# A change to a kernel

A Trainium2 kernel in raw Bass. Each change is traced through the code before it is run; then its result is given, and at the end why.

## The inputs

From the reference program:

~~~python
kernel_name = 'mk_decoder_postln_d2_seqx_r4_f9ab96'
~~~

The reference program's inputs, by name, type and shape:

~~~text
x: float32 [32, 256, 256]
ctx_1024: float32 [32, 256, 256]
mask_BxS2_bf1: bool [32, 256]
L0_attn_Wq: float32 [256, 1024]
L0_attn_bq: float32 [1024]
L0_attn_Wk: float32 [256, 1024]
L0_attn_bk: float32 [1024]
L0_attn_Wv: float32 [256, 1024]
L0_attn_bv: float32 [1024]
L0_attn_Wo: float32 [1024, 256]
L0_attn_bo: float32 [256]
L0_xattn_igate_w: float32 [8, 768]
L0_xattn_igate_b: float32 [8]
L0_xattn_fgate_w: float32 [8, 768]
L0_xattn_fgate_b: float32 [8]
L0_xattn_out_w: float32 [256]
L0_ffn_w_gate: float32 [1024, 256]
L0_ffn_w_up: float32 [1024, 256]
L0_ffn_w_down: float32 [256, 1024]
L1_attn_norm_w: float32 [256]
L1_attn_norm_b: float32 [256]
L1_attn_in_w: float32 [256, 1024]
L1_attn_in_b: float32 [1024]
L1_attn_conv_w: float32 [512, 4]
L1_attn_conv_b: float32 [512]
L1_attn_bc_w: float32 [512, 32]
L1_attn_bc_b: float32 [32]
L1_attn_dtr_w: float32 [512, 16]
L1_attn_dtr_b: float32 [16]
L1_attn_dt_w: float32 [16, 512]
L1_attn_dt_b: float32 [512]
L1_attn_out_w: float32 [512, 256]
L1_attn_out_b: float32 [256]
L1_xattn_Wq: float32 [256, 256]
L1_xattn_bq: float32 [256]
L1_xattn_Wkv: float32 [256, 512]
L1_xattn_bkv: float32 [512]
L1_xattn_Wp: float32 [256, 256]
L1_xattn_bp: float32 [256]
L1_ffn_weight: float32 [256, 256]
~~~

## The kernel

This version passes the check below. Parts that the changes do not touch are left out, as marked.

~~~python
from contextlib import ExitStack
import numpy as np
import concourse.bass as bass
from concourse import mybir
B, S, D = 32, 256, 256
P = 128
TB, KC = S // P, D // P
SLOTS = 2
TURNS = B // SLOTS
AH, AD = 16, 64
POOL = 4
INNER = AH * AD
# ... lines 13 to 18 stand in the diff
NS = 16
TAPS = 4
DT_MIN, DT_MAX = 0.001, 0.1
DECAY_SPAN = 68.0
XH, XD = 16, 16
QPIECES, KPIECES = (0, 0, 1, 0, 2, 1), (0, 1, 0, 2, 0, 1)
SK = len(QPIECES) * XD + 1
HB = P // XD
EPS = 1e-5
MAGIC = 1.5 * 2.0 ** 23
# ... lines 29 to 35 stand in the diff
    ident = np.eye(P, dtype=f)
    pool = np.zeros((P, TB, POOL), f)
    pool[:, :, 0] = tok == 0
    for c in range(1, POOL):
        pool[:, :, c] = ((tok > 64 * (c - 1)) & (tok <= 64 * c)) / 64.0
# ... lines 41 to 47 stand in the diff
    row = 0
    for n in range(NS):
        rate = float(f(DT_MAX)) * (n + 1)
        for tokens in np.array_split(np.arange(S), int(np.ceil(rate * S / DECAY_SPAN))):
# ... lines 52 to 56 left out
            if len(after):
                decu[row, tokens], decc[row, after] = np.exp(rate * (tokens - end)), np.exp(rate * (end - after))
                rep[[n, NS + n], [0, 1], row] = 1.0
                row += 1
# ... lines 61 to 67 stand in the diff
    ALU, ACT, AX = mybir.AluOpType, mybir.ActivationFunctionType, mybir.AxisListType
    MUL, ADD, SUB, MAX, MIN = ALU.mult, ALU.add, ALU.subtract, ALU.max, ALU.min
    V, T, G, A = nc.vector, nc.tensor, nc.gpsimd, nc.scalar
# ... lines 71 to 74 left out
    with ctx:
        ctx.enter_context(nc.allow_non_contiguous_dma(reason="small vectors of the prologue"))
        def sb(name, shape, dt=f32):
            return ctx.enter_context(nc.sbuf_tensor(name, shape, dt))
        def sem(name):
            return ctx.enter_context(nc.semaphore(name))
        PS = ctx.enter_context(nc.psum_tensor("PS", [P, 8, 512], f32))
        ident = sb("ident", [P, P])
        identb = sb("identb", [P, P], bf16)
        amask = sb("amask", [P, TB * HC])
# ... lines 85 to 90 stand in the diff
        mhalf = sb("mhalf", [P, 16])
        ones8 = sb("ones8", [MH, S])
# ... lines 93 to 96 left out
        hw_b = sb("hw_b", [P, D])
# ... lines 98 to 150 left out
        with ExitStack() as early:
            def tmp(name, shape, dt=f32):
                return early.enter_context(nc.sbuf_tensor(name, shape, dt))
# ... lines 154 to 194 left out
            def _(sp):
                sp.wait_ge(tiles_set, 1)
                def load(dst, src):
                    loads[0] += 1
                    sp.dma_start(dst, src).then_inc(w_loaded, 16)
# ... lines 200 to 209 left out
                for t, n in ((bqT, "L0_attn_bq"), (bkT, "L0_attn_bk"), (bvT, "L0_attn_bv"), (inb, "L1_attn_in_b"),
                             (cb, "L1_attn_conv_b"), (dtb, "L1_attn_dt_b")):
                    load(t[:], a[n].rearrange("(k p) -> p k", p=P))
# ... lines 213 to 218 stand in the diff
                             (hw_b, "L0_xattn_out_w")):
                    load(t[:], row(n))
                load(bv_b[:], row("L1_xattn_bkv", D))
# ... lines 222 to 340 left out
            def _(act):
# ... lines 342 to 370 left out
                for r in range(IC):
                    act.wait_ge(vals_made, r + 1)
                    at = 1 + 2 * (r % 2)
                    A.activation(valsT[:, 2 * r:2 * r + 2, :], PS[:, at:at + 2, 0:D], ACT.Copy).then_inc(vals_kept, 1)
                for n in range(3):
                    for half in range(2):
                        act.wait_ge(tern_turned, 2 * n + half + 1)
                        at = 2048 * (1 + half)
# ... lines 379 to 386 left out
            def _(dve):
                count = [0]
                def link(ins):
                    count[0] += 1
                    ins.then_inc(pro_dve, 1)
                    dve.wait_ge(pro_dve, count[0])
# ... lines 393 to 414 left out
                for n in range(3):
                    dve.wait_ge(raw_loaded, 16 * (n + 1))
                    V.tensor_reduce(wsum[:, n:n + 1], wraw[:], axis=AX.X, op=ADD,
                                    apply_absolute_value=True).then_inc(mean_summed, 1)
# ... lines 419 to 425 left out
                    V.tensor_tensor(wtb[:], wt1, wraw[:], SUB).then_inc(tern_made, 1)
                    dve.wait_ge(tern_made, n + 1)
        def pair(name, shape, dt=f32):
            return [sb(f"{name}{s}", shape, dt) for s in range(SLOTS)]
        xin = pair("xin", [P, TB, D])
# ... lines 431 to 441 stand in the diff
        stats = pair("stats", [P, TB, 6])
        mv = pair("mv", [P, TB, 2])
        rstd = pair("rstd", [P, TB])
        small = pair("small", [P, 8, TB])
        arena = [sb(f"arena{s}", [P, ARENA]) for s in range(SLOTS)]
        def carve(s, at, *dims):
            n = int(np.prod(dims))
            flat = arena[s][:, at:at + n]
            if len(dims) == 1:
                return flat
            names = " ".join("abcd"[:len(dims)])
            return flat.rearrange(f"p ({names}) -> p {names}", **dict(zip("abcd", dims)))
# ... lines 454 to 457 left out
        FA = [carve(s, 256, S) for s in range(SLOTS)]
        LF = [carve(s, 512, S) for s in range(SLOTS)]
# ... lines 460 to 475 stand in the diff
        TH = [carve(s, 1024, FI) for s in range(SLOTS)]
        P2 = [carve(s, 2048, TB, FI) for s in range(SLOTS)]
# ... lines 478 to 495 left out
        def half(s, at, n):
            return carve(s, at, n // 2).bitcast(bf16)
        QK = [carve(s, 0, 2, KC * S) for s in range(SLOTS)]
        QKH = [half(s, 1024, 2 * KC * S).rearrange("p (o n) -> p o n", o=2) for s in range(SLOTS)]
        QKR = [carve(s, 1536, 2, KC * S) for s in range(SLOTS)]
        QKM = [half(s, 2560, 2 * KC * S).rearrange("p (o n) -> p o n", o=2) for s in range(SLOTS)]
# ... lines 502 to 514 stand in the diff
            return [sem(n) for n in names]
        x_in = [sem(f"x_in{s}") for s in range(SLOTS)]
# ... lines 517 to 556 stand in the diff
            eng.wait_ge(what, i * SLOTS + (s + 1))
        def nth(eng, what, i, per_turn, n):
            eng.wait_ge(what, i * per_turn + n)
        def settled(eng):
            eng.sem_inc(passed, 1)
# ... lines 562 to 572 left out
        XLOADS, CLOADS = 4 * 16, 2 * 16
# ... lines 574 to 611 left out
        def _(g):
            with g.Fori(0, TURNS) as i:
                def pow_half(s, k):
                    nth(g, ln_var, i, LNS * SLOTS, SLOTS * k + s + 1)
                    G.tensor_tensor(rstd[s][:], rstd[s][:], mhalf[:, 0:TB], ALU.pow).then_inc(ln_rstd, 1)
# ... lines 617 to 619 left out
                    last.then_inc(x_added, 1)
                for s in PAIR:
# ... lines 622 to 646 stand in the diff
                    pow_half(s, 2)
                for s in PAIR:
# ... lines 649 to 657 left out
                with g.If(branch(g, i)):
                    for s in PAIR:
# ... lines 660 to 662 left out
                        G.affine_select(out=diag, in_=diag, compare_op=ALU.is_ge, fill=0.0, base=0,
                                        pattern=[[0, 2], [1, P]], channel_multiplier=-1).then_inc(ss_masked, 1)
# ... lines 665 to 671 left out
                for s in PAIR:
                    g.wait_ge(c_in[s], i * CLOADS + CLOADS)
# ... lines 674 to 678 left out
                    G.tensor_scalar(STK[s][1][SK - 1:SK], mrow[s][:].unsqueeze(1).broadcast_to([1, XH, S]),
                                    -NEG, NEG, MUL, ADD).then_inc(mask_placed, 1)
                once(g, mask_placed, i, SLOTS - 1)
                for s in PAIR:
                    pow_half(s, 5)
                for s in PAIR:
# ... lines 685 to 691 stand in the diff
                    count[0] += 1
                    ins.then_inc(act_chain, 1)
                    act.wait_ge(act_chain, i * K_ACT + count[0])
                def keep(dst, ps, made, kept, s, n=1):
                    once(act, made, i, s)
                    A.activation(dst, ps, ACT.Copy).then_inc(kept, 1)
# ... lines 698 to 703 left out
                for s in PAIR:
                    once(act, sc_less_max, i, s)
                    A.activation(SC[s], SC[s], ACT.Exp).then_inc(sc_exp, 1)
# ... lines 707 to 710 left out
                for s in PAIR:
# ... lines 712 to 714 left out
                    A.activation(LF[s][0:MH], FA[s][0:MH], ACT.Ln, bias=1.0).then_inc(logsig, 1)
                for s in PAIR:
                    once(act, gm_turned, i, s)
                    ps = bank(s, 1)[:, 256:256 + 4 * MH].rearrange("p (g t h) -> p g t h", g=2, t=TB)
                    A.activation(GT[s], ps, ACT.Copy)
                    A.activation(EM[s], ps[:, 1], ACT.Exp, scale=-1.0).then_inc(em_made, 1)
                for s in PAIR:
                    once(act, em_made, i, s)
                    for r in range(4):
                        nth(act, rm_cast, i, 4 * SLOTS, 4 * s + r + 1)
                        for u in range(2):
                            h = 2 * r + u
                            ps = bank(s, 2 + r % 2)[:, u * S:(u + 1) * S]
                            A.activation(DC[s][:, h, 0:S], ps, ACT.Exp, scale=-1.0, bias=GT[s][:, 0, 0, h:h + 1])
# ... lines 729 to 734 stand in the diff
                                 ACT.Copy).then_inc(q_kept, 1)
                for tb in range(TB):
                    for s in PAIR:
                        nth(act, gu_made, i, TB * SLOTS, SLOTS * tb + s + 1)
                        A.activation(TH[s], bank(s, 0, 2), ACT.Tanh, scale=small[s][:, 2, tb:tb + 1]).then_inc(th_made, 1)
                for s in PAIR:
                    once(act, p2_scaled, i, s)
                    for tb in range(TB):
                        last = A.activation(P2[s][:, tb, :], P2[s][:, tb, :], ACT.Copy, bias=MAGIC,
                                            scale=small[s][:, 5, tb:tb + 1])
                    last.then_inc(p2_shifted, 1)
                for tb in range(TB):
                    for s in PAIR:
                        nth(act, r_turned, i, TB * SLOTS, SLOTS * tb + s + 1)
                        A.activation(RT16[s][:, :, tb * P:(tb + 1) * P],
                                     bank(s, tb).bitcast(bf16).rearrange("p (q n) -> p q n", q=FC),
                                     ACT.Copy).then_inc(r_kept, 1)
                for s in PAIR:
                    once(act, n_turned, i, s)
                    for kc in range(KC):
                        last = A.activation(xT[s][:, kc, :], bank(s, 0)[:, kc * S:(kc + 1) * S], ACT.Identity,
                                            scale=nwb[:, 0, kc:kc + 1], bias=nwb[:, 1, kc:kc + 1])
# ... lines 757 to 787 left out
                with act.Else():
                    for s in PAIR:
                        once(act, dt_made, i, s)
                        for n in range(NS):
                            if n >= 2:
                                nth(act, yc_made, i, NS * SLOTS, NS * s + n - 1)
                            A.activation(AB[s][n % 2][:, :, 1:], DT[s][:, :, 1:], ACT.Exp,
                                         scale=-float(n + 1)).then_inc(ab_made, 1)
# ... lines 796 to 806 left out
                def stack(s, r):
                    o, pair_ = divmod(r, XH // 2)
                    nth(act, placed, i, XH * SLOTS, XH * s + r + 1)
                    rows = SK - o
                    dst = STK[s][o][0:rows, 2 * pair_:2 * pair_ + 2, :].rearrange("p h n -> p (h n)")
                    if o == 0:
                        A.activation(dst, bank(s, r % 4)[0:rows], ACT.Identity, bias=maskrow[0:rows]).then_inc(stacked, 1)
                    else:
                        A.activation(dst, bank(s, r % 4)[0:rows], ACT.Copy).then_inc(stacked, 1)
                def weights(s, h):
# ... lines 817 to 819 left out
                    A.activation(PT[s][h % 2], bank(s, h % 2).rearrange("p (t n) -> p t n", t=TB), ACT.Exp,
                                 scale=XD ** -0.5).then_inc(pt_made, 1)
# ... lines 822 to 824 left out
                for s in PAIR:
                    once(act, mx_turned, i, s)
# ... lines 827 to 832 stand in the diff
                    keep(xT[s][:], turned(s), x5_turned, x5_kept, s)
                assert count[0] == K_ACT, count[0]
        @block.tensor
        def _(pe):
            with pe.Fori(0, TURNS) as i:
# ... lines 838 to 843 left out
                def product(dst, lhs, rhs, n):
                    for k in range(n):
                        last = T.matmul(dst, lhs(k), rhs(k), start=(k == 0), stop=(k == n - 1))
                    return last
                def toks(tb):
                    return slice(tb * P, (tb + 1) * P)
                for s in PAIR:
                    pe.wait_ge(x_in[s], i * XLOADS + XLOADS)
                    turn(s, xin[s], x_turned)
                    pe.wait_ge(c_in[s], i * CLOADS + CLOADS)
                    turn(s, cin[s], c_turned, 2)
                for s in PAIR:
                    once(pe, x_kept, i, s)
                    for tb in range(TB):
                        dst = bank(s, 1)[:, tb * HC:(tb + 1) * HC]
# ... lines 859 to 868 left out
                for s in PAIR:
# ... lines 870 to 873 left out
                    last.then_inc(att_out, 1)
# ... lines 875 to 877 left out
                for s in PAIR:
                    once(pe, x1_kept, i, s)
                    once(pe, c_kept, i, s)
                    dst = bank(s, 1)[0:64, 0:S]
# ... lines 882 to 886 left out
                for s in PAIR:
                    once(pe, gm_made, i, s)
                    settled(pe)
                    for g2 in range(2):
                        for tb in range(TB):
                            at = 256 + (2 * g2 + tb) * MH
# ... lines 893 to 913 stand in the diff
                    nth(pe, decay_made, i, 4 * SLOTS, 4 * s + 4)
# ... lines 915 to 927 stand in the diff
                    for kc in range(KC):
                        for tb in range(TB):
                            last = T.transpose(b16[:, kc * S + tb * P:kc * S + (tb + 1) * P],
                                               QB16[s][:, tb, kc * P:(kc + 1) * P], identb[:])
                    last.then_inc(q_turned, 1)
                for tb in range(TB):
                    for s in PAIR:
# ... lines 935 to 942 left out
                        last.then_inc(gu_made, 1)
                for tb in range(TB):
                    for s in PAIR:
# ... lines 946 to 949 left out
                        last.then_inc(r_turned, 1)
# ... lines 951 to 1067 left out
                def scores_of(s, h):
# ... lines 1069 to 1076 left out
                    last.then_inc(s_made, 1)
                def turn_maxima(s):
# ... lines 1079 to 1081 left out
                    last.then_inc(mx_turned, 1)
                def shifted(s, h):
# ... lines 1084 to 1087 left out
                    for sb_ in range(TB):
                        dst = bank(s, h % 2)[:, sb_ * S:(sb_ + 1) * S]
                        T.matmul(dst, STK[s][1][0:SK, h, toks(sb_)], STK[s][0][0:SK, h, :], start=True, stop=False)
                        last = T.matmul(dst, maxput[:, h:h + 1].broadcast_to([P, P]), MT3[s], start=False, stop=True)
# ... lines 1092 to 1101 stand in the diff
                    stacks(1, r)
                    scores_of(0, r)
# ... lines 1104 to 1110 left out
                turn_maxima(1)
                for h in range(XH):
# ... lines 1113 to 1119 stand in the diff
                for s in PAIR:
                    once(pe, ao_kept, i, s)
# ... lines 1122 to 1124 left out
                    last.then_inc(xproj_made, 1)
# ... lines 1126 to 1132 left out
                                       lambda k: sgT[:, k, :], KC)
                    last.then_inc(y_made, 1)
# ... lines 1135 to 1142 stand in the diff
                    count[0] += 1
                    ins.then_inc(dve_chain, 1)
                    dve.wait_ge(dve_chain, i * K_DVE + count[0])
                def ln_stats(s, src):
# ... lines 1147 to 1153 left out
                    V.tensor_scalar(rstd[s][:], mv[s][:, :, 1], EPS, None, ADD).then_inc(ln_var, 1)
# ... lines 1155 to 1167 left out
                for s in PAIR:
# ... lines 1169 to 1172 left out
                    V.tensor_tensor(SC[s].rearrange("p t h c -> p (t h) c"), SC[s].rearrange("p t h c -> p (t h) c"),
                                    AM[s].rearrange("p t h -> p (t h)").unsqueeze(2).broadcast_to([P, TB * AH, POOL]),
                                    SUB).then_inc(sc_less_max, 1)
                for s in PAIR:
                    once(dve, sc_exp, i, s)
                    link(V.tensor_reduce(AM[s], SC[s], axis=AX.X, op=ADD))
                    link(V.reciprocal(AM[s], AM[s]))
                    V.tensor_tensor(SC[s].rearrange("p t h c -> p (t h) c"), SC[s].rearrange("p t h c -> p (t h) c"),
# ... lines 1181 to 1186 stand in the diff
                for s in PAIR:
                    ln_apply(s, R[s], X[s], 0, x1_ready)
# ... lines 1189 to 1192 left out
                for s in PAIR:
                    once(dve, logsig, i, s)
                    link(V.scalar_tensor_tensor(LF[s][0:MH], FX[s][0:MH], 0.0, LF[s][0:MH], MIN, SUB))
                    link(V.tensor_tensor_scan(CS[s][0:MH], ones8[:], LF[s][0:MH], 0.0, MUL, ADD))
# ... lines 1197 to 1238 stand in the diff
                for s in PAIR:
                    sm = small[s]
# ... lines 1241 to 1249 left out
                    V.tensor_scalar(QB16[s], QF[s], -MAGIC, 127.0, ADD, MIN).then_inc(q_made, 1)
                for tb in range(TB):
                    for s in PAIR:
# ... lines 1253 to 1255 left out
                        V.tensor_tensor(P2[s][:, tb, :], TH[s], bank(s, 2, 2), MUL).then_inc(gu_used, 1)
                        nth(dve, gu_used, i, TB * SLOTS, SLOTS * tb + s + 1)
                        link(V.tensor_reduce(sm[:, 4, tb:tb + 1], P2[s][:, tb, :], axis=AX.X, op=MAX,
                                             apply_absolute_value=True))
# ... lines 1260 to 1337 left out
                with dve.Else():
# ... lines 1339 to 1341 left out
                    for s in PAIR:
                        once(dve, pads_set, i, s)
                        for n in range(NS):
                            ps = bank(s, 2 + n % 2)
# ... lines 1346 to 1353 left out
                            V.tensor_tensor(YC[s][n % 2], HS[s], ps[:, S:].unsqueeze(1).broadcast_to([P, CB, S]), MUL)\
                             .then_inc(yc_made, 1)
                    for s in PAIR:
                        nth(dve, y_summed, i, NS * SLOTS, NS * (s + 1))
                        V.tensor_tensor(XA[s].rearrange("p c n -> p (c n)"), bank(s, 0, 2),
                                        ZG[s].rearrange("p c n -> p (c n)"), MUL).then_inc(g_made, 1)
# ... lines 1360 to 1366 left out
                def split(s, o):
                    nth(dve, qk_high, i, 2 * SLOTS, 2 * s + o + 1)
                    link(V.tensor_tensor(QKR[s][:, o], QK[s][:, o], QKH[s][:, o], SUB))
                    link(V.tensor_copy(QKM[s][:, o], QKR[s][:, o]))
                    V.tensor_tensor(QKL[s][:, o], QKR[s][:, o], QKM[s][:, o], SUB).then_inc(qk_split, 1)
# ... lines 1372 to 1378 stand in the diff
                                               bv_b[:].rearrange("p (h d) -> p h d", d=XD), ADD)
                    last.then_inc(vx_made, 1)
                    split(s, 1)
                for s in PAIR:
                    for h in range(XH):
                        nth(dve, s_made, i, XH * SLOTS, XH * s + h + 1)
                        V.tensor_reduce(MX[s][:, :, h], bank(s, h % 4).rearrange("p (t n) -> p t n", t=TB), axis=AX.X,
                                        op=MAX, negate=True).then_inc(mx_made, 1)
# ... lines 1387 to 1397 stand in the diff
                                               OR[s][:, tb].unsqueeze(2).broadcast_to([P, XH, XD]), MUL)
                    last.then_inc(ao_made, 1)
# ... lines 1400 to 1429 left out
~~~

## The check

Each version is built for the chip and then run in the instruction-level simulator with its race detector on. The run must end, and the outputs must be finite and agree with the reference within bounds. A version can fail by a data race, a semaphore race, a deadlock, NaN or inf, wrong values, a read of memory that it has not written, or a refusal by the build. The simulator fills memory that was never written with NaN and refuses most reads of bytes that still belong to an earlier tile.

## Change 1, to the kernel above

~~~diff
--- before.py
+++ after.py
@@ -13,6 +13,7 @@
 IC = INNER // P
 HC = AH * POOL
 MH, MD = 8, 32
+MC = P // MD
 FI = 1024
 FC = FI // P
 CH, CB = 512, 4
@@ -29,7 +30,7 @@
 NEG = -2.0 ** 100
 LNS = 7
 ARENA = 11536
-K_DVE = 207
+K_DVE = 209
 def constants():
     f = np.float32
     tok = np.arange(S).reshape(TB, P).T
@@ -41,7 +42,8 @@
     seen = 64 * np.arange(POOL)[None, None, None, :] <= tok[:, :, None, None]
     amask = np.where(np.broadcast_to(seen, (P, TB, AH, POOL)), 0.0, NEG).astype(f)
     maxput = np.zeros((P, XH), f)
-    maxput[np.arange(3 * XH), np.arange(3 * XH) % XH] = 1.0
+    for part in range(3):
+        maxput[32 * part + np.arange(XH), np.arange(XH)] = 1.0
     maskrow = np.zeros((P, 1), f)
     maskrow[SK - 1] = 1.0
     decu, decc, rep = np.zeros((P, S)), np.zeros((P, S)), np.zeros((2 * NS, 2, P))
@@ -61,7 +63,7 @@
     assert row <= P
     decu *= float(f(DT_MAX))
     return {"c_ident": ident, "c_pool": pool.reshape(P, -1), "c_amask": amask.reshape(P, -1),
-            "c_maxput": maxput, "c_maskrow": maskrow, "c_dec": np.hstack([decu, decc]).astype(f),
+            "c_headrows": np.kron(np.eye(MC), np.ones((MD, 1))).astype(f), "c_maxput": maxput, "c_maskrow": maskrow, "c_dec": np.hstack([decu, decc]).astype(f),
             "c_rep": rep.reshape(2 * NS, 2 * P).astype(f)}
 def build(nc, a, out):
     f32, bf16 = mybir.dt.float32, mybir.dt.bfloat16
@@ -85,6 +87,7 @@
         place = sb("place", [P, 2, 3, HB, SK + 1], bf16)
         maxput = sb("maxput", [P, XH], bf16)
         maskrow = sb("maskrow", [P, 1])
+        headrows = sb("headrows", [P, MC])
         onesrow = sb("onesrow", [1, P])
         onesm = sb("onesm", [P, P])
         chmean = sb("chmean", [P, NS])
@@ -213,6 +216,7 @@
                 load(amask[:], a["c_amask"])
                 load(maxput32[:], a["c_maxput"])
                 load(maskrow[:], a["c_maskrow"])
+                load(headrows[:], a["c_headrows"])
                 load(dec[:], a["c_dec"])
                 load(rep[:], a["c_rep"])
                 for t, n in ((bo_b, "L0_attn_bo"), (ob_b, "L1_attn_out_b"), (bp_b, "L1_xattn_bp"),
@@ -431,11 +435,13 @@
         cin = pair("cin", [P, TB, D])
         mrow = pair("mrow", [1, S], mybir.dt.uint8)
         MX3 = pair("MX3", [P, TB, P], bf16)
+        RM3 = pair("RM3", [P, S], bf16)
         keys = pair("keys", [P, KC, HC])
         kbias = pair("kbias", [1, HC])
         vals = pair("vals", [HC, D])
         xT = pair("xT", [P, KC, S])
         cT = pair("cT", [P, KC, S])
+        cTh = pair("cTh", [P, MH, S])
         X = pair("X", [P, TB, D])
         XB = pair("XB", [P, TB, D])
         R = pair("R", [P, TB, D])
@@ -460,16 +466,20 @@
         CS = [carve(s, 768, S) for s in range(SLOTS)]
         GM = [carve(s, 1024, 2, S) for s in range(SLOTS)]
         RM = [carve(s, 1536, S) for s in range(SLOTS)]
+        RR = [carve(s, 11104, S) for s in range(SLOTS)]
+        RN = [carve(s, 11360, S // 2).bitcast(bf16) for s in range(SLOTS)]
+        VM = [carve(s, 11488, TB, MH) for s in range(SLOTS)]
         GT = [carve(s, 1792, 2, TB, MH) for s in range(SLOTS)]
         EM = [carve(s, 1824, TB, MH) for s in range(SLOTS)]
         NR = [carve(s, 1840, TB, MH) for s in range(SLOTS)]
         HM = [carve(s, 1856, TB * MH) for s in range(SLOTS)]
         HV = [carve(s, 1872, TB * MH) for s in range(SLOTS)]
-        VA = [carve(s, 1888, TB, MH, MD + 1) for s in range(SLOTS)]
-        HH = [carve(s, 2416, TB, MH, MD) for s in range(SLOTS)]
-        HQ = [carve(s, 2928, TB, MH, MD) for s in range(SLOTS)]
-        DC = [carve(s, 3440, MH, 384) for s in range(SLOTS)]
-        CC = [carve(s, 6512, MH, 384) for s in range(SLOTS)]
+        VA = [carve(s, 1888, TB, MH, 2 * MD) for s in range(SLOTS)]
+        HH = [carve(s, 2912, TB, MH, MD) for s in range(SLOTS)]
+        HQ = [carve(s, 3424, TB, MH, MD) for s in range(SLOTS)]
+        OM = [carve(s, 10080, MH // 2, S) for s in range(SLOTS)]
+        DC = [carve(s, 3936, MH, 384) for s in range(SLOTS)]
+        CC = [carve(s, 7008, MH, 384) for s in range(SLOTS)]
         QF = [carve(s, 0, TB, D) for s in range(SLOTS)]
         QB16 = [carve(s, 512, 256).bitcast(bf16).rearrange("p (t n) -> p t n", t=TB) for s in range(SLOTS)]
         QT16 = [carve(s, 768, 256).bitcast(bf16).rearrange("p (k n) -> p k n", k=KC) for s in range(SLOTS)]
@@ -502,13 +512,14 @@
         QKL = [half(s, 3072, 2 * KC * S).rearrange("p (o n) -> p o n", o=2) for s in range(SLOTS)]
         STK = [[half(s, 3584 + 2048 * o, XH * S).rearrange("p (h n) -> p h n", h=XH) for o in range(2)]
                for s in range(SLOTS)]
-        VX = [carve(s, 7680, TB, XH, XD + 1) for s in range(SLOTS)]
-        MX = [carve(s, 8224, TB, XH) for s in range(SLOTS)]
-        MXR = [carve(s, 8256, TB, XH) for s in range(SLOTS)]
-        MT3 = [half(s, 8288, S) for s in range(SLOTS)]
-        PT = [[carve(s, 8416 + 512 * k, TB, S) for k in range(2)] for s in range(SLOTS)]
-        OR = [carve(s, 9440, TB, XH) for s in range(SLOTS)]
-        AO = [carve(s, 9472, TB, XH, XD) for s in range(SLOTS)]
+        VX = [carve(s, 7680, TB, XH, 2 * XD) for s in range(SLOTS)]
+        MX = [carve(s, 8704, TB, XH) for s in range(SLOTS)]
+        MXR = [carve(s, 8736, TB, XH) for s in range(SLOTS)]
+        MT3 = [half(s, 8768, S) for s in range(SLOTS)]
+        PT = [[carve(s, 8896 + 512 * k, TB, S) for k in range(2)] for s in range(SLOTS)]
+        OT = [carve(s, 0, XH // 4, S) for s in range(SLOTS)]
+        OR = [carve(s, 9920, TB, XH) for s in range(SLOTS)]
+        AO = [carve(s, 9952, TB, XH, XD) for s in range(SLOTS)]
         def bank(s, k, n=1):
             return PS[:, 4 * s + k, :] if n == 1 else PS[:, 4 * s + k:4 * s + k + n, :].rearrange("p b n -> p (b n)")
         def sems(*names):
@@ -517,40 +528,42 @@
         c_in = [sem(f"c_in{s}") for s in range(SLOTS)]
         y_out = [sem(f"y_out{s}") for s in range(SLOTS)]
         (x_turned, x_kept, c_turned, c_kept, sc_made, sc_less_max, sc_exp, att_made, att_turned, att_kept,
-         att_out, att_res) = sems("x_turned", "x_kept", "c_turned", "c_kept", "sc_made", "sc_less_max", "sc_exp",
-                                  "att_made", "att_turned", "att_kept", "att_out", "att_res")
+         att_out) = sems("x_turned", "x_kept", "c_turned", "c_kept", "sc_made", "sc_less_max", "sc_exp",
+                                  "att_made", "att_turned", "att_kept", "att_out")
         ln_var, ln_rstd = sems("ln_var", "ln_rstd")
         x_added = sem("x_added")
         (va_made, x1_ready, x1_turned, x1_kept, gates_made, fx_made, logsig, gm_made, gm_turned, em_made, rm_cast,
-         decay_made, decay_masked, qk_made, cc_made, pv_made, hv_made, hr_made, ml_res) = sems(
+         decay_made, decay_masked, qk_made, cc_made, pv_made, hv_made, hr_made) = sems(
             "va_made", "x1_ready", "x1_turned", "x1_kept", "gates_made", "fx_made", "logsig", "gm_made", "gm_turned",
             "em_made", "rm_cast", "decay_made", "decay_masked", "qk_made", "cc_made", "pv_made", "hv_made",
-            "hr_made", "ml_res")
+            "hr_made")
         (q_made, q_turned, q_kept, gu_made, th_made, gu_used, p2_scaled, p2_shifted, r_made, r_turned, r_kept,
-         ff_out, ff_res) = sems("q_made", "q_turned", "q_kept", "gu_made", "th_made", "gu_used", "p2_scaled",
-                                "p2_shifted", "r_made", "r_turned", "r_kept", "ff_out", "ff_res")
+         ff_out) = sems("q_made", "q_turned", "q_kept", "gu_made", "th_made", "gu_used", "p2_scaled",
+                                "p2_shifted", "r_made", "r_turned", "r_kept", "ff_out")
         (n_made, n_turned, n_kept, xb_made, xp_kept, z_made, z_half, z_tanh, xc_made, xc_tanh, xa_made, bcd_made,
          bcd_kept, dt_raw, dt_low, dt_soft, dt_made, dtm_made, u_made, bc_cast, ab_made, yc_made, y_summed, g_made,
-         mo_made, mo_res) = sems(
+         mo_made) = sems(
             "n_made", "n_turned", "n_kept", "xb_made", "xp_kept", "z_made", "z_half", "z_tanh", "xc_made", "xc_tanh",
             "xa_made", "bcd_made", "bcd_kept", "dt_raw", "dt_low", "dt_soft", "dt_made", "dtm_made", "u_made",
-            "bc_cast", "ab_made", "yc_made", "y_summed", "g_made", "mo_made", "mo_res")
+            "bc_cast", "ab_made", "yc_made", "y_summed", "g_made", "mo_made")
         (x4_ready, x4_turned, x4_kept, qk_proj, qk_high, qk_split, v_made, vx_made, mask_placed, placed, stacked,
-         s_made, mx_made, mx3_made, mx_turned, mt_kept, st_made, pt_made, xo_made, ao_made, ao_turned, ao_kept,
+         s_made, mx_made, mx3_made, mx_turned, mt_kept, st_made, pt_made, xo_made, xo_kept, xo_turned, ao_made, ao_turned, ao_kept,
          xproj_made) = sems(
             "x4_ready", "x4_turned", "x4_kept", "qk_proj", "qk_high", "qk_split", "v_made", "vx_made",
             "mask_placed", "placed", "stacked", "s_made", "mx_made", "mx3_made", "mx_turned", "mt_kept", "st_made",
-            "pt_made", "xo_made", "ao_made", "ao_turned", "ao_kept", "xproj_made")
+            "pt_made", "xo_made", "xo_kept", "xo_turned", "ao_made", "ao_turned", "ao_kept", "xproj_made")
         x5_ready, x5_turned, x5_kept, y_made, y_ready = sems("x5_ready", "x5_turned", "x5_kept", "y_made", "y_ready")
         pads_set = sem("pads_set")
-        mx3_clear = sem("mx3_clear")
+        rm_split, vm_made, hsq_made = sems("rm_split", "vm_made", "hsq_made")
+        ch_made, pv_kept, pv_turned = sems("ch_made", "pv_kept", "pv_turned")
+        zeros_set = sem("zeros_set")
         passed = sem("passed")
         at_clip = sb("at_clip", [1, 1], mybir.dt.int32)
         least_made, least_turned, flag_made = sems("least_made", "least_turned", "flag_made")
         (rep_made, uc_made, ss_made, ss_kept, ss_masked, xa_turned, xa_kept, yf_made) = sems(
             "rep_made", "uc_made", "ss_made", "ss_kept", "ss_masked", "xa_turned", "xa_kept", "yf_made")
         x3_ready = sem("x3_ready")
-        dve_chain, act_chain, pool_chain = sem("dve_chain"), sem("act_chain"), sem("pool_chain")
+        dve_chain, act_chain = sem("dve_chain"), sem("act_chain")
         Y = pair("Y", [P, TB, D])
         PAIR = range(SLOTS)
         def once(eng, what, i, s):
@@ -622,25 +635,31 @@
                     g.wait_ge(x_in[s], i * XLOADS + XLOADS)
                     add_bias(s, xin, bo_b)
                 for s in PAIR:
-                    g.wait_ge(c_in[s], i * CLOADS + CLOADS)
+                    pow_half(s, 0)
+                for s in PAIR:
+                    once(g, c_kept, i, s)
+                    for kc in range(KC):
+                        last = G.tensor_tensor(cTh[s][:, MC * kc:MC * (kc + 1), :], cT[s][:, kc, :].unsqueeze(1)
+                                               .broadcast_to([P, MC, S]), headrows[:].unsqueeze(2)
+                                               .broadcast_to([P, MC, S]), MUL)
+                    last.then_inc(ch_made, 1)
+                for s in PAIR:
+                    once(g, vm_made, i, s)
                     settled(g)
-                    G.memset(VA[s][:, :, :, MD:MD + 1], 1.0)
-                    for tb in range(TB):
-                        last = G.tensor_copy(VA[s][:, tb, :, 0:MD], cin[s][:, tb, :].rearrange("p (h d) -> p h d", d=MD))
+                    G.memset(VA[s][:, :, :, MD:], 1.0)
+                    for tb in range(TB):
+                        last = G.tensor_tensor(VA[s][:, tb, :, 0:MD], cin[s][:, tb, :].rearrange("p (h d) -> p h d", d=MD),
+                                               VM[s][:, tb].unsqueeze(2).broadcast_to([P, MH, MD]), ADD)
                     last.then_inc(va_made, 1)
                 for s in PAIR:
-                    pow_half(s, 0)
-                for s in PAIR:
-                    nth(g, decay_made, i, 4 * SLOTS, 4 * (s + 1))
-                    settled(g)
-                    for at in (0, 256):
-                        last = G.affine_select(out=DC[s][:, :, at:at + P], in_=DC[s][:, :, at:at + P],
-                                               compare_op=ALU.is_ge, fill=0.0, base=0,
-                                               pattern=[[0, MH], [1, P]], channel_multiplier=-1)
-                    last.then_inc(decay_masked, 1)
-                for s in PAIR:
-                    once(g, hv_made, i, s)
-                    G.tensor_tensor(HV[s], HV[s], mhalf[:], ALU.pow).then_inc(hr_made, 1)
+                    for r in range(4):
+                        nth(g, decay_made, i, 4 * SLOTS, 4 * s + r + 1)
+                        settled(g)
+                        for at in (0, 256):
+                            two = DC[s][:, 2 * r:2 * r + 2, at:at + P]
+                            last = G.affine_select(out=two, in_=two, compare_op=ALU.is_ge, fill=0.0, base=0,
+                                                   pattern=[[0, 2], [1, P]], channel_multiplier=-1)
+                        last.then_inc(decay_masked, 1)
                 for s in PAIR:
                     pow_half(s, 1)
                 for s in PAIR:
@@ -685,7 +704,7 @@
                     pow_half(s, 6)
         @block.scalar
         def _(act):
-            K_ACT = 2 * SLOTS
+            K_ACT = 3 * SLOTS
             with act.Fori(0, TURNS) as i:
                 count = [0]
                 def link(ins):
@@ -729,6 +748,17 @@
                             last = A.activation(DC[s][:, h, S:S + P], ps[:, P:S], ACT.Exp, scale=-1.0,
                                                 bias=GT[s][:, 0, 1, h:h + 1])
                         last.then_inc(decay_made, 1)
+                for s in PAIR:
+                    once(act, pv_made, i, s)
+                    A.activation(OM[s].rearrange("p q n -> p (q n)"), bank(s, 2, 2), ACT.Copy).then_inc(pv_kept, 1)
+                for s in PAIR:
+                    once(act, pv_turned, i, s)
+                    A.activation(HQ[s], PS[:, 4 * s:4 * s + 2, :].rearrange("p t (h d) -> p t h d", h=MH)[:, :, :, 0:MD],
+                                 ACT.Square).then_inc(hsq_made, 1)
+                for s in PAIR:
+                    once(act, hv_made, i, s)
+                    link(A.activation(HV[s], HV[s], ACT.Ln))
+                    A.activation(HV[s], HV[s], ACT.Exp, scale=-0.5).then_inc(hr_made, 1)
                 for s in PAIR:
                     once(act, q_turned, i, s)
                     A.activation(QT16[s], bank(s, 0).bitcast(bf16)[:, 0:KC * S].rearrange("p (k n) -> p k n", k=KC),
@@ -827,6 +857,8 @@
                     A.activation(MT3[s], bank(s, 0).bitcast(bf16)[:, 0:S], ACT.Copy).then_inc(mt_kept, 1)
                     for h in range(XH):
                         weights(s, h)
+                    nth(act, xo_made, i, XH * SLOTS, XH * (s + 1))
+                    A.activation(OT[s].rearrange("p q n -> p (q n)"), bank(s, 2, 2), ACT.Copy).then_inc(xo_kept, 1)
                 for s in PAIR:
                     keep(xT[s][:], turned(s), ao_turned, ao_kept, s)
                 for s in PAIR:
@@ -893,21 +925,23 @@
                             last = T.transpose(bank(s, 1)[:, at:at + MH], GM[s][0:MH, g2, toks(tb)], ident[0:MH, 0:MH])
                     last.then_inc(gm_turned, 1)
                 for s in PAIR:
+                    once(pe, rm_split, i, s)
                     for r in range(4):
                         if r >= 2:
                             nth(pe, decay_made, i, 4 * SLOTS, 4 * s + r - 1)
                         for u in range(2):
-                            last = T.matmul(bank(s, 2 + r % 2)[:, u * S:(u + 1) * S], ident[0:MH, 2 * r + u:2 * r + u + 1].broadcast_to([MH, P]),
-                                            RM[s][0:MH], start=True, stop=True)
+                            last = T.matmul(bank(s, 2 + r % 2)[:, u * S:(u + 1) * S], maxput[:, 2 * r + u:2 * r + u + 1].broadcast_to([P, P]),
+                                            RM3[s][:], start=True, stop=True)
                         last.then_inc(rm_cast, 1)
                 for s in PAIR:
                     once(pe, em_made, i, s)
+                    once(pe, ch_made, i, s)
                     def scores(h):
-                        rows, kc = slice(MD * (h % 4), MD * (h % 4) + MD), h // 4
+                        kc = h // MC
                         if h >= 2:
                             nth(pe, cc_made, i, MH * SLOTS, MH * s + h - 1)
-                        T.matmul(bank(s, h % 2)[:, 0:S], cT[s][rows, kc, 0:P], xT[s][rows, kc, :], start=True, stop=True)
-                        T.matmul(bank(s, h % 2)[:, S:S + P], cT[s][rows, kc, P:S], xT[s][rows, kc, P:S],
+                        T.matmul(bank(s, h % 2)[:, 0:S], cTh[s][:, h, 0:P], xT[s][:, kc, :], start=True, stop=True)
+                        T.matmul(bank(s, h % 2)[:, S:S + P], cTh[s][:, h, P:S], xT[s][:, kc, P:S],
                                  start=True, stop=True).then_inc(qk_made, 1)
                     scores(0)
                     scores(1)
@@ -915,13 +949,18 @@
                     once(pe, va_made, i, s)
                     for h in range(MH):
                         nth(pe, cc_made, i, MH * SLOTS, MH * s + h + 1)
-                        at = slice(h * (MD + 1), (h + 1) * (MD + 1))
-                        T.matmul(bank(s, 2)[:, at], CC[s][:, h, 0:P], VA[s][:, 0, h, :], start=True, stop=True)
-                        T.matmul(bank(s, 3)[:, at], CC[s][:, h, P:S], VA[s][:, 0, h, :], start=True, stop=False)
-                        last = T.matmul(bank(s, 3)[:, at], CC[s][:, h, S:S + P], VA[s][:, 1, h, :], start=False, stop=True)
+                        dst = bank(s, 2, 2)[2 * MD * (h % 2):2 * MD * (h % 2 + 1), S * (h // 2):S * (h // 2 + 1)]
+                        T.matmul(dst, VA[s][:, 0, h, :], CC[s][:, h, 0:S], start=True, stop=False)
+                        last = T.matmul(dst[:, P:S], VA[s][:, 1, h, :], CC[s][:, h, S:S + P], start=False, stop=True)
                         if h + 2 < MH:
                             scores(h + 2)
                     last.then_inc(pv_made, 1)
+                for s in PAIR:
+                    once(pe, pv_kept, i, s)
+                    for tb in range(TB):
+                        for q in range(MH // 2):
+                            last = T.transpose(bank(s, tb)[:, q * P:(q + 1) * P], OM[s][:, q, toks(tb)], ident[:])
+                    last.then_inc(pv_turned, 1)
                 for s in PAIR:
                     once(pe, q_made, i, s)
                     b16 = bank(s, 0).bitcast(bf16)
@@ -1092,10 +1131,15 @@
                     last.then_inc(st_made, 1)
                 def weighted(s, h):
                     nth(pe, pt_made, i, XH * SLOTS, XH * s + h + 1)
-                    for tb in range(TB):
-                        last = product(bank(s, 2 + tb)[:, h * (XD + 1):(h + 1) * (XD + 1)],
-                                       lambda k: PT[s][h % 2][:, k, toks(tb)], lambda k: VX[s][:, k, h, :], TB)
-                    last.then_inc(xo_made, 1)
+                    q, j = divmod(h, 4)
+                    product(bank(s, 2, 2)[32 * j:32 * j + 32, q * S:(q + 1) * S], lambda k: VX[s][:, k, h, :],
+                            lambda k: PT[s][h % 2][:, k, :], TB).then_inc(xo_made, 1)
+                def turn_heads(s):
+                    once(pe, xo_kept, i, s)
+                    for tb in range(TB):
+                        for q in range(XH // 4):
+                            last = T.transpose(bank(s, tb)[:, q * P:(q + 1) * P], OT[s][:, q, toks(tb)], ident[:])
+                    last.then_inc(xo_turned, 1)
                 for r in range(XH):
                     stacks(0, r)
                 for r in range(XH):
@@ -1113,7 +1157,10 @@
                     shifted(1, h)
                     if h:
                         weighted(1, h - 1)
+                    if h == 2:
+                        turn_heads(0)
                 weighted(1, XH - 1)
+                turn_heads(1)
                 for s in PAIR:
                     once(pe, ao_made, i, s)
                     turn(s, AO[s].rearrange("p t h d -> p t (h d)"), ao_turned)
@@ -1135,8 +1182,9 @@
         @block.vector
         def _(dve):
             for s in PAIR:
-                V.memset(MX3[s][:], 0.0).then_inc(mx3_clear, 1)
-            dve.wait_ge(mx3_clear, SLOTS)
+                V.memset(RM3[s][:], 0.0)
+                V.memset(MX3[s][:], 0.0).then_inc(zeros_set, 1)
+            dve.wait_ge(zeros_set, SLOTS)
             with dve.Fori(0, TURNS) as i:
                 count = [0]
                 def link(ins):
@@ -1181,6 +1229,10 @@
                                     AM[s].rearrange("p t h -> p (t h)").unsqueeze(2).broadcast_to([P, TB * AH, POOL]),
                                     MUL).then_inc(att_made, 1)
                 for s in PAIR:
+                    dve.wait_ge(c_in[s], i * CLOADS + CLOADS)
+                    link(V.tensor_reduce(VM[s], cin[s][:].rearrange("p t (h d) -> p t h d", d=MD), axis=AX.X, op=ADD))
+                    V.tensor_scalar(VM[s], VM[s], -1.0 / MD, None, MUL).then_inc(vm_made, 1)
+                for s in PAIR:
                     once(dve, att_out, i, s)
                     nth(dve, x_added, i, 3 * SLOTS, s + 1)
                     residual(s, bank(s, 3), XB, 0)
@@ -1197,42 +1249,40 @@
                     link(V.scalar_tensor_tensor(GM[s][0:MH, 0], bank(s, 1)[0:MH, 0:S], igb[:], CS[s][0:MH], ADD, SUB))
                     link(V.tensor_tensor_scan(RM[s][0:MH], GM[s][0:MH, 0], GM[s][0:MH, 0], -3e38, MAX, MAX))
                     V.tensor_tensor(GM[s][0:MH, 1], CS[s][0:MH], RM[s][0:MH], ADD).then_inc(gm_made, 1)
-                for s in PAIR:
-                    once(dve, decay_masked, i, s)
+                    link(V.tensor_copy(RM3[s][0:MH], RM[s][0:MH]))
+                    link(V.tensor_tensor(RR[s][0:MH], RM[s][0:MH], RM3[s][0:MH], SUB))
+                    link(V.tensor_copy(RN[s][0:MH], RR[s][0:MH]))
+                    V.tensor_copy(RM3[s][32:32 + MH], RN[s][0:MH])
+                    V.tensor_tensor(RM3[s][64:64 + MH], RR[s][0:MH], RN[s][0:MH], SUB).then_inc(rm_split, 1)
+                for s in PAIR:
                     for h in range(MH):
+                        nth(dve, decay_masked, i, 4 * SLOTS, 4 * s + h // 2 + 1)
                         nth(dve, qk_made, i, MH * SLOTS, MH * s + h + 1)
                         V.scalar_tensor_tensor(CC[s][:, h, :], bank(s, h % 2)[:, 0:384], MD ** -0.5, DC[s][:, h, :],
                                                MUL, MUL).then_inc(cc_made, 1)
                 for s in PAIR:
-                    once(dve, pv_made, i, s)
+                    once(dve, pv_turned, i, s)
                     once(dve, em_made, i, s)
-                    ps = PS[:, 4 * s + 2:4 * s + 4, 0:MH * (MD + 1)].rearrange("p t (h d) -> p t h d", h=MH)
+                    ps = PS[:, 4 * s:4 * s + 2, :].rearrange("p t (h d) -> p t h d", h=MH)
                     link(V.tensor_reduce(NR[s], ps[:, :, :, MD:MD + 1], axis=AX.X, op=MAX, apply_absolute_value=True))
                     link(V.tensor_tensor(NR[s], NR[s], EM[s], MAX))
                     link(V.tensor_scalar(NR[s], NR[s], 1e-6, None, ADD))
                     link(V.reciprocal(NR[s], NR[s]))
-                    for tb in range(TB):
-                        last = V.tensor_tensor(HH[s][:, tb], ps[:, tb, :, 0:MD],
-                                               NR[s][:, tb].unsqueeze(2).broadcast_to([P, MH, MD]), MUL)
-                    link(last)
-                    hh = HH[s].rearrange("p t h d -> p (t h) d")
-                    hq = HQ[s].rearrange("p t h d -> p (t h) d")
-                    link(V.tensor_reduce(HM[s], hh, axis=AX.X, op=ADD))
-                    link(V.tensor_scalar(HM[s], HM[s], 1.0 / MD, None, MUL))
-                    link(V.tensor_tensor(hh, hh, HM[s].unsqueeze(2).broadcast_to([P, TB * MH, MD]), SUB))
-                    link(V.tensor_tensor(hq, hh, hh, MUL))
-                    link(V.tensor_reduce(HV[s], hq, axis=AX.X, op=ADD))
-                    link(V.tensor_scalar(HV[s], HV[s], 1.0 / MD, EPS, MUL, ADD))
-                    V.tensor_copy(HM[s], HV[s]).then_inc(hv_made, 1)
+                    once(dve, hsq_made, i, s)
+                    link(V.tensor_reduce(HV[s], HQ[s].rearrange("p t h d -> p (t h) d"), axis=AX.X, op=ADD))
+                    nr = NR[s].rearrange("p t h -> p (t h)")
+                    link(V.tensor_tensor(HM[s], nr, nr, MUL))
+                    link(V.tensor_tensor(HV[s], HV[s], HM[s], MUL))
+                    V.tensor_scalar(HV[s], HV[s], 1.0 / MD, EPS, MUL, ADD).then_inc(hv_made, 1)
                 for s in PAIR:
                     once(dve, hr_made, i, s)
-                    hh = HH[s].rearrange("p t h d -> p (t h) d")
-                    link(V.tensor_tensor(hh, hh, HV[s].unsqueeze(2).broadcast_to([P, TB * MH, MD]), MUL))
-                    for tb in range(TB):
-                        flat = HH[s][:, tb].rearrange("p h d -> p (h d)")
-                        last = V.tensor_tensor(flat, flat, hw_b[:], MUL)
-                    link(last)
-                    link(V.tensor_tensor(R[s][:], HH[s].rearrange("p t h d -> p t (h d)"), X[s][:], ADD))
+                    link(V.tensor_tensor(HM[s], NR[s].rearrange("p t h -> p (t h)"), HV[s], MUL))
+                    ps = PS[:, 4 * s:4 * s + 2, :].rearrange("p t (h d) -> p t h d", h=MH)
+                    link(V.tensor_tensor(HH[s], ps[:, :, :, 0:MD], HM[s].rearrange("p (t h) -> p t h", t=TB).unsqueeze(3)
+                                         .broadcast_to([P, TB, MH, MD]), MUL))
+                    flat = HH[s].rearrange("p t h d -> p t (h d)")
+                    link(V.tensor_tensor(flat, flat, hw_b[:].unsqueeze(1).broadcast_to([P, TB, D]), MUL))
+                    link(V.tensor_tensor(R[s][:], flat, X[s][:], ADD))
                     ln_stats(s, R[s])
                 for s in PAIR:
                     ln_apply(s, R[s], X[s], 1)
@@ -1372,7 +1422,7 @@
                 for s in PAIR:
                     split(s, 0)
                     once(dve, v_made, i, s)
-                    V.memset(VX[s][:, :, :, XD:XD + 1], 1.0)
+                    V.memset(VX[s][:, :, :, XD:], 1.0)
                     for sb_ in range(TB):
                         last = V.tensor_tensor(VX[s][:, sb_, :, 0:XD],
                                                bank(s, 2)[:, sb_ * D:(sb_ + 1) * D].rearrange("p (h d) -> p h d", d=XD),
@@ -1387,11 +1437,11 @@
                     nth(dve, mx_made, i, XH * SLOTS, XH * (s + 1))
                     link(V.tensor_copy(MX3[s][:, :, 0:XH], MX[s]))
                     link(V.tensor_tensor(MXR[s], MX[s], MX3[s][:, :, 0:XH], SUB))
-                    link(V.tensor_copy(MX3[s][:, :, XH:2 * XH], MXR[s]))
-                    V.tensor_tensor(MX3[s][:, :, 2 * XH:3 * XH], MXR[s], MX3[s][:, :, XH:2 * XH], SUB).then_inc(mx3_made, 1)
-                for s in PAIR:
-                    nth(dve, xo_made, i, XH * SLOTS, XH * (s + 1))
-                    ps = PS[:, 4 * s + 2:4 * s + 4, 0:XH * (XD + 1)].rearrange("p t (h d) -> p t h d", h=XH)
+                    link(V.tensor_copy(MX3[s][:, :, 32:32 + XH], MXR[s]))
+                    V.tensor_tensor(MX3[s][:, :, 64:64 + XH], MXR[s], MX3[s][:, :, 32:32 + XH], SUB).then_inc(mx3_made, 1)
+                for s in PAIR:
+                    once(dve, xo_turned, i, s)
+                    ps = PS[:, 4 * s:4 * s + 2, :].rearrange("p t (h d) -> p t h d", h=XH)
                     link(V.reciprocal(OR[s], ps[:, :, :, XD]))
                     for tb in range(TB):
                         last = V.tensor_tensor(AO[s][:, tb], ps[:, tb, :, 0:XD],
~~~

### Trace

1. Hunks in order.
- `MC`=4; `K_DVE` 207 to 209; `maxput` ones go to rows 0-15, 32-47, 64-79; new `c_headrows`, `headrows` [128,4] and its load.
- New pairs `RM3` [128,256] bf16 and `cTh` [128,8,256].
- Arena: `RR`, `RN`, `VM`, `OM`, `OT` new; `VA`, `VX` widened; `HH` through `CC` and `MX` through `AO` moved.
- Semaphores: six removed, nine added.
- Pool: head-masked `cTh`, centred `VA`, masking per pair of heads, no pow on `HV`.
- Scalar: copies to `OM` and `OT`, a square to `HQ`, Ln/Exp on `HV`; `K_ACT` 3 per slot.
- Tensor: `rm_cast` from `RM3`, scores from `cTh`, transposed products into banks 2-3, turns into banks 0-1.
- Vector: clears, `VM`, `RM3` split, shorter norm, wider `VX`, `MX3` columns at 32 and 64.

2. Chain counts. Per slot, Vector adds 1 link (`VM`) and 3 (`RM3`, `RR`, `RN`). The norm block had 4+1+6=11 and has 4+3=7. The `hr_made` block had 3 and has 4. Net is 4-4+1=+1 per slot, +2 in all: 209. Scalar adds one link per slot, so 3*2=6. Both close.

3. Arena layout. `VA` 1888+1024=2912; `HH` to 3424; `HQ` to 3936; `DC` to 7008; `CC` to 10080; `OM` to 11104; `RR` to 11360; `RN` to 11488; `VM` to 11504, under 11536. In attention: `VX` 7680+1024=8704; `MX` 8736; `MXR` 8768; `MT3` 8896; `PT` 9920; `OR` 9952; `AO` 10464. `OT` at 0..1024 covers only `QK`, whose last printed use is `split`, long before all 16 `xo_made`. No live overlap appears.

4. SBUF space. `cTh` adds 16 KiB, `RM3` 1 KiB, `headrows` 16 bytes. The two arenas are 92,288 bytes. The weight tensors are left out, so the total cannot be formed; a residual build risk stays.

5. Does `RM3` deliver the right maxima? Vector writes rows 0-7 (bf16 of `RM`), then `RN` to 32-39, then the rest to 64-71. Column h of `maxput` is one at rows h, 32+h, 64+h, so the matmul over 128 rows sums the three parts. The other rows are zero from `V.memset(RM3[s][:], 0.0)`. Output partition starts are 0, 32, 64; the two inputs of the last subtract both start at 0, so no cross-quadrant pair. The memset precedes a later Vector increment, `zeros_set`, waited to 2. The tensor side waits `rm_split`. Three bf16 parts of 8 bits cover fp32's 24. `RM3` is reused next turn only after Vector has consumed later results of the tensor queue. Closed.

6. `MX3`: columns 0-15, 32-47, 64-79 match the same `maxput`; the rest were cleared. Closed by `MX3[s][:, :, 64:64 + XH]`.

7. `cTh`: Pool waits `c_kept` and writes heads 4kc..4kc+3 as `cT` times `headrows`, one on 32 rows of each head. `scores(h)` with kc=h//4 multiplies by full `xT`, which leaves the head's 32 rows. Tensor waits `ch_made`. Next turn `c_kept` follows tensor transposes issued after this turn's scores, and the Trainium skill states that matmuls complete in program order. Closed.

8. `VA`: Vector waits `c_in`, writes `VM` = -mean; Pool waits `vm_made`, adds. `c_in` reaches Pool through Vector. Ones fill columns 32-63. No deadlock: Pool's earlier `pow_half(s, 0)` needs Vector's first `ln_stats`, which needs `att_out` and no `va_made`. Whether the reload of `cin` waits for these reads is in lines left out.

9. Decay masks. Pool waits `decay_made` 4s+r+1; for s=1, r=3 that is 8. Vector head h=7, s=0 waits 4. Could products overwrite banks 2-3 while Scalar still reads r=3? Vector can now finish head 0 early, but the tensor side waits `nth(pe, decay_made, i, 4 * SLOTS, 4 * s + 4)` first. Closed.

10. Transposed products. h=0: partitions 0-63, bank 2, columns 0-255. h=1: partitions 64-127. h=2: partitions 0-63, columns 256-511, whose start clears bits of a finished group, not data. h=7: partitions 64-127, bank 3, columns 256-511. `VA` block 0 against all 256 tokens, block 1 accumulated onto columns 128-255, whose bits are set. Columns 0-127 never get a stop of their own; the Trainium skill's PSUM page says the last-matmul flag has no observable effect. The second matmul does stop the same bank and quadrants.

11. Turn. Index q*128+64*(h%2)+d equals 64h+d, as `(h d)` with h=8 reads. Banks 0-1 are free: all `cc_made` preceded `pv_made`. `pv_kept` guards `OM`.

12. Norm arithmetic. Values are centred, so weighted sums have zero head mean. `HV` = sum(ps²)·NR²/32+EPS, then exp(-0.5 ln). `HM` = NR·that, `HH` = ps·HM. Equal to the old result. `HV`'s Ln is linked before Exp.

13. Bank sharing. After `pv_turned`, Scalar squares banks 4s and 4s+1 columns 0-31 of each head, while Vector's `V.tensor_reduce(NR[s], ps[:, :, :, MD:MD + 1]...)` reads column 32 in the same banks. `once(dve, hsq_made, i, s)` comes only later. Nothing orders the two reads. The PSUM page of the Trainium skill says two engines in one bank and quadrant collide, reads against reads included. On the chip this is a fault. No byte is written by either, so a detector of memory races has no conflicting pair; one that tracks banks for reads would report it. This stays open.

14. Later readers: `HH`'s PSUM read follows `hr_made`, after Scalar's square. The q transposes wait `q_made`, downstream of both.

15. Cross attention. h=15: q=3, j=3, partitions 96-127, bank 3, columns 256-511. Quadrants are separate and each product closes before the next. Turned index is 32h+d, matching h=16; ones at column 16. `turn_heads(0)` at h=2 waits `xo_kept`, which Scalar issues before slot 1's weights, given slot 0's 16 products. The line issuing product 15 of slot 0 falls in lines left out. Tensor has needed `mt_kept` of slot 1 by then, behind the same Scalar copy, so no new cycle shows.

16. Semaphores. Net three more. Uses of the removed names would have to lie in unprinted lines.

17. Weighing. No certain failure was traced. Ranked risks: unordered reads of one bank in step 13 (B), then the unformed space total (H). The riskiest new write, products into banks 2-3, is closed by the full `decay_made` wait. The forecast is that it passes.

Verdict before the run: it passes the check (chance of passing: 64 in 100).

### Result

The version failed with a data race.

~~~text
PsumBankConflict: PSUM bank conflict (core 0): DVE READ(PS) and the earlier Activation READ(PS) both use PSUM bank 0, partitions 0-31, and nothing orders them: the earlier instruction is Activation instruction #137 and engine DVE is only synchronized with Activation instructions through #135.
Prior Instruction I-1168 : ACT Activation wait:S[pv_turned]>=R[Activation_tmp_1051] out=[dt.float32@arena0_set+3424:[[11536, 128], [1, 512]]] in=[dt.float32@PS_set:[[4096, 128], [64, 16], [1, 32]], 0, 1, 0] func=ActivationFunctionType.Square  update:S[hsq_made]++1
Current Instruction I-3514 : DVE TensorReduce wait:S[em_made]>=R[DVE_tmp_3226] out=[dt.float32@arena0_set+1840:[[11536, 128], [1, 16]]] in=[dt.float32@PS_set+32:[[4096, 128], [64, 16], [1, 1]]] op=AluOpType.max axis=AxisListType.X apply_absolute_value=True  update:S[dve_chain]++1
~~~

## Trying a fix

Step 13 found this fault: the Activation `Square` on `PS`, 32 of every 64 columns, meets the DVE `TensorReduce` at `PS` offset 32, `op=max`, in bank 0, partitions 0-31. Both follow `pv_turned`; DVE lacks `hsq_made`, waited only four links later. The repair moves that wait above the reduction.

~~~diff
--- before.py
+++ after.py
@@ -1263,4 +1263,5 @@
                 for s in PAIR:
                     once(dve, pv_turned, i, s)
+                    once(dve, hsq_made, i, s)
                     once(dve, em_made, i, s)
                     ps = PS[:, 4 * s:4 * s + 2, :].rearrange("p t (h d) -> p t h d", h=MH)
@@ -1269,5 +1270,4 @@
                     link(V.tensor_scalar(NR[s], NR[s], 1e-6, None, ADD))
                     link(V.reciprocal(NR[s], NR[s]))
-                    once(dve, hsq_made, i, s)
                     link(V.tensor_reduce(HV[s], HQ[s].rearrange("p t h d -> p (t h) d"), axis=AX.X, op=ADD))
                     nr = NR[s].rearrange("p t h -> p (t h)")
~~~

`hsq_made` is raised by the square itself, so every later Vector read of banks 0 and 1 follows it, for both slots. The square needs only `pv_turned` and earlier Scalar work, so no cycle arises; `K_DVE` stays 209 because only a wait moves. The cross-attention turn has no Scalar read beside Vector's. The remaining risk is a later fault hidden so far, in the order around `xo_kept` or in left-out lines. Chance of passing: 74 in 100.

The patched version passed the check.

The pass confirms that ordering the reduction after the square is enough for the check; the patched version was not run on a chip. It cures the fault for both slots and gives up the overlap of Vector's `NR` chain with the square. No other printed place needs the same mend.

## Why change 1 failed

The deciding rule is in the message and in the Trainium skill's PSUM page: two engines need an order between their accesses to one bank and 32-partition quadrant, reads against reads included, and disjoint columns do not help. Before the change Vector alone read the products after `pv_made`, and squared in SBUF with `V.tensor_tensor(hq, hh, hh, MUL)`.

A chip would be harmed whenever the reads overlap: the page reports an error status and wrong data from colliding readers.

The trace in hindsight. Step 13 found the exact pair and cited the rule, then left it open: "No byte is written by either, so a detector of memory races has no conflicting pair". That rested the forecast on a guess about the checker, where the cited rule already decided the case. The run shows that the checker applies it to reads too.

Step 17 then wrote "No certain failure was traced". The missing order does not depend on timing, since no wait holds either read back for the other, so it was a certain breach of the cited rule. Step 17 did rank it first among the risks, but still forecast a pass.

The recounts hold: 209 Vector links, 6 Scalar links, the arena offsets, and nine semaphores added against six removed. The open space total of step 4 played no part, and the patched version keeps those allocations.

To carry over. When a change lets two different engines access one PSUM bank and 32-partition quadrant, check that a semaphore, or a chain of them, orders those accesses, even when both only read and their columns are disjoint. Moving part of an elementwise step from Vector to Scalar, so that both read one matmul result, is one such change.
